# Two cross-attention layers with normalisation, feed-forward and routed experts

A Trainium2 kernel in raw Bass, and a series of changes to it. Each change is traced through the code, then its result is given.

Each `attention` pass runs 16 batches of 12 key tiles, with one program per engine and only semaphores ordering the engines. The sync engine loads `land` and `nat`; the scalar engine makes the high parts, and the pool and vector engines subtract to get the low parts (`clo`, `qlo`, `nlo`, `plo`) for split-precision matmuls. The tensor engine forms scores up to `LAG` tiles ahead, accumulates values in `psO`, and closes a batch through `sums`, the vector engine's `invert`, `spread` and `normalise`. In the first pass it also runs 73 side jobs per batch for the following batch, alternating between two PSUM banks, so that job k waits for the consumer of job k - 2. `batches` unrolls batches 0, 1, 14 and 15 and loops over the rest two at a time.

## The inputs

The reference program's inputs, by name, type and shape:

~~~text
x: float32 [16, 56, 256]
ctx_1024: float32 [16, 1500, 128]
mask_BxS2_bf1: bool [16, 1500]
L0_xattn_Wq: float32 [256, 2048]
L0_xattn_Wk: float32 [128, 1024]
L0_xattn_Wv: float32 [128, 1024]
L0_xattn_Wo: float32 [2048, 256]
L0_ffn_factors: float32 [8, 256, 256]
L0_ffn_bias: float32 [256]
L1_xattn_Wq: float32 [256, 2048]
L1_xattn_Wk: float32 [128, 2048]
L1_xattn_Wv: float32 [128, 2048]
L1_xattn_Wo: float32 [2048, 256]
L1_xattn_gq: float32 [128]
L1_xattn_gk: float32 [128]
L1_ffn_w_router: float32 [256, 16]
L1_ffn_we1: float32 [16, 256, 128]
L1_ffn_we3: float32 [16, 256, 128]
L1_ffn_we2: float32 [16, 128, 256]
L1_ffn_ws1: float32 [256, 512]
L1_ffn_ws3: float32 [256, 512]
L1_ffn_ws2: float32 [512, 256]
~~~

## The kernel

This version passes the check below. Parts that the changes do not touch are left out, as marked.

~~~python
from collections import namedtuple
from contextlib import ExitStack
import concourse.bass as bass
from concourse import mybir
F32 = mybir.dt.float32
F32R = mybir.dt.float32r
BF16 = mybir.dt.bfloat16
U8 = mybir.dt.uint8
ALU = mybir.AluOpType
ACT = mybir.ActivationFunctionType
AX = mybir.AxisListType
B, QS, D = 16, 56, 256
S, C = 1500, 128
H, HD, G0 = 16, 128, 8
KT, NT = 125, 12
QW, HALF = H * QS, H * QS // 2
TT, NTT = 112, 8
KC = D // 128
RANK, E, HS = 8, 16, 512
NEXP = E + HS // 128
TOPK = 4
LN_EPS = 1e-5
RMS_EPS = 1e-5
MASKED = 32768.0
SCALE = float(HD) ** -0.5
MC, NMC = 500, 3
QBLK = 8
NG = 4
DVE_G = 3
STEPS = ["MMMMMA"] * 3 + ["MMMNNA"] * 3 + ["NNNNNA"] * 2 + ["TNNNNNA"] + ["NNNNNA"] * 3
SIDE = "".join(STEPS)
NSIDE = len(SIDE)
STEP_AT = [sum(len(x) for x in STEPS[:t]) for t in range(NT + 1)]
SIDE_V = sum(x != "A" for x in SIDE)
SIDE_A = SIDE.count("A")
assert (SIDE.count("M"), SIDE.count("N"), SIDE_A) == (QBLK * NMC, NT * DVE_G, NT) and NSIDE % 2 == 1
def need(eng, sem, value):
    if isinstance(value, int) and value <= 0:
        return
    eng.wait_ge(sem, value)
def side_number(k):
    return SIDE[:k].count(SIDE[k])
def side_done(s, batch, k):
    if SIDE[k] == "A":
        return s.side_act, SIDE_A * batch + SIDE[:k + 1].count("A")
    return s.side_dve, SIDE_V * batch + sum(x != "A" for x in SIDE[:k + 1])
def layer_norm_vector(dve, m, s):
    for j in range(NTT):
        dve.bn_stats(m.stats[:, j, :], m.x[:, j, :]).then_inc(s.ln_stats, 1)
    dve.wait_ge(s.ln_stats, NTT)
    for j in range(NTT):
        dve.bn_aggr(m.meanvar[:, j, :], m.stats[:, j, :]).then_inc(s.ln_aggr, 1)
    dve.wait_ge(s.ln_aggr, NTT)
    dve.tensor_scalar(m.vareps[:, :], m.meanvar[:, :, 1], LN_EPS, None, ALU.add).then_inc(s.ln_var, 1)
# ... lines 55 to 60 left out
def layer_norm_scalar(act, m, s):
    act.wait_ge(s.ln_var, 1)
    act.activation(m.std[:, :], m.vareps[:, :], ACT.Sqrt).then_inc(s.ln_std, 1)
LN_SEMAPHORES = ["ln_stats", "ln_aggr", "ln_var", "ln_std", "ln_rstd", "xn"]
def semaphores(sem, tag, names):
    return namedtuple("Semaphores", names)(*[sem(f"{tag}_{n}") for n in names])
# ... lines 67 to 69 left out
    def __init__(self, jobs, sems, count=8):
        self.jobs, self.sems, self.count = jobs, sems, count
    def number(self, n):
        return sum(j[0] == self.jobs[n][0] for j in self.jobs[:n + 1])
    def wait_free(self, pe, n):
        if n >= self.count:
            pe.wait_ge(self.sems[self.jobs[n - self.count][0]], self.number(n - self.count))
def before_attention(nc, m, a, tag, sem):
# ... lines 78 to 85 left out
    with ExitStack() as ctx:
        sb = lambda n, sh, dt: ctx.enter_context(nc.sbuf_tensor(f"{tag}_{n}", sh, dt))
        bk = [ctx.enter_context(nc.psum_tensor(f"{tag}_bk{i}", [128, 512], F32)) for i in range(8)]
# ... lines 89 to 98 left out
        def _(sp):
            sp.dma_start(wqT[:, :, :], a.wqT0).then_inc(s.ld_w0, 16)
            sp.dma_start(wkT0[:, :, :], a.wkT0).then_inc(s.ld_w0, 16)
            sp.dma_start(m.x[:, :, :], a.x).then_inc(s.ld_x, 16)
            sp.dma_start(wkT1[:, :, :], a.wkT1).then_inc(s.ld_w1, 16)
            sp.dma_start(wk1[:, :], a.wk1).then_inc(s.ld_w1, 16)
            sp.dma_start(masku[:, :, :], a.mask_cols).then_inc(s.ld_mask, 16)
            sp.dma_start(m.ident[:, :], a.ident).then_inc(s.ld_const, 16)
            sp.dma_start(m.diag[:, :], a.diag).then_inc(s.ld_const, 16)
            sp.dma_start(m.row_of[:, :, :], a.row_of).then_inc(s.ld_const, 16)
            sp.dma_start(m.pick[:, :, :], a.pick).then_inc(s.ld_const, 16)
        @block.scalar
        def _(act):
# ... lines 112 to 114 left out
            for n, (who, kind, i) in enumerate(jobs):
                bank = bk[n % 8]
                if kind == "fold":
                    act.wait_ge(s.ready, n + 1)
                    act.activation(fold[:, 2 * i:2 * i + 2, :, :], bank[:, :], ACT.Copy, scale=SCALE).then_inc(s.on_act, 1)
                elif kind == "gram":
                    act.wait_ge(s.ready, n + 1)
                    act.activation(m.norm_hi[:, 512 * i:512 * i + 512], bank[:, :], ACT.Copy).then_inc(s.g_hi, 1)
                elif kind == "turn":
                    act.wait_ge(s.ready, n + 1)
                    act.activation(m.xnT[:, i // 2, HALF * (i % 2):HALF * (i % 2) + HALF], bank[:, 0:HALF],
                                   ACT.Copy).then_inc(s.on_act, 1)
                elif who == "act":
                    act.wait_ge(s.ready, n + 1)
                    h, half = i // 2, i % 2
# ... lines 130 to 132 left out
        def _(dve):
# ... lines 134 to 146 left out
            for n, (who, kind, i) in enumerate(jobs):
                bank = bk[n % 8]
                if who != "dve":
                    continue
                dve.wait_ge(s.ready, n + 1)
                if kind == "gram":
                    dve.wait_ge(s.g_hi, i + 1)
                    cols = slice(512 * i, 512 * i + 512)
                    dve.tensor_tensor(m.norm_lo[:, cols], bank[:, :], m.norm_hi[:, cols].bitcast(F32),
                                      ALU.subtract).then_inc(s.on_dve, 1)
                elif kind == "valid":
                    dve.tensor_scalar(m.valid[:, :], bank[:, 0:B], 1.0, None, ALU.min).then_inc(s.on_dve, 1)
                else:
# ... lines 160 to 163 left out
        def _(pe):
            for n, (who, kind, i) in enumerate(jobs):
                bank = bk[n % 8]
                banks.wait_free(pe, n)
                if kind == "fold":
                    if i == 0:
                        pe.wait_ge(s.ld_w0, 32)
                    for c in range(4):
                        h, kc = 2 * i + c // 2, c % 2
                        last = pe.matmul(bank[:, 128 * c:128 * c + 128], wqT[:, h, 128 * kc:128 * kc + 128],
                                         wkT0[:, h // 2, :], start=True, stop=True)
                elif kind == "gram":
                    if i == 0:
                        pe.wait_ge(s.ld_w1, 32)
                    for c in range(4):
                        h = 4 * i + c
                        last = pe.matmul(bank[:, 128 * c:128 * c + 128], wkT1[:, h, :], wkT1[:, h, :],
                                         start=True, stop=True)
                elif kind == "valid":
                    pe.wait_ge(s.mcount, 2)
                    pe.wait_ge(s.const, 1)
                    last = pe.matmul(bank[:, 0:B], m.ones[0:KT, :], msum[:, :], start=True, stop=True)
                elif kind == "turn":
                    if i == 0:
                        pe.wait_ge(s.ld_const, 64)
# ... lines 189 to 201 left out
def attention(nc, m, a, tag, sem, first):
    s = semaphores(sem, tag, [
        "ld_land", "ld_nat", "ld_mask", "ctx_hi", "ctx_lo", "q_hi", "q_lo", "nat_hi", "nat_lo", "xq", "mask_row",
        "scores", "scaled", "probs", "p_hi", "p_lo0", "p_lo1", "pv", "acc", "den", "inv", "spread", "o_raw", "o_done",
        "side_pe", "side_dve", "side_act", "negmax", "rk_pre", "dve_passed", "pool_passed"])
    consumed = s.probs if first else s.scaled
    LAG = 1 if first else 2
    NP = 2 if first else 3
    POOL_LO = NT // 2 if first else 0
    with ExitStack() as ctx:
        sb = lambda n, sh, dt: ctx.enter_context(nc.sbuf_tensor(f"{tag}_{n}", sh, dt))
        psum = lambda n, sh: ctx.enter_context(nc.psum_tensor(f"{tag}_{n}", sh, F32))
# ... lines 214 to 221 left out
        P = [sb(f"probs{i}", [KT, QW], F32) for i in range(NP)]
# ... lines 223 to 241 left out
        def slot_of(par, t):
            return (par, 1 - par)[t] if first and t < 2 else (par + 1 + t) % 2 if first else t % 2
        def norm_slot(par):
            return slots[:, par, :, :] if first else norm_banks[:, :, :]
        def low_done(eng, b, t):
            if POOL_LO:
                eng.wait_ge((s.p_lo0, s.p_lo1)[t % 2], POOL_LO * b + t // 2 + 1)
            else:
                eng.wait_ge(s.p_lo1, NT * b + t + 1)
        def batches(eng, body):
            body(0, 0, True, True)
            body(1, 1, True, True)
            with eng.Fori(1, B // 2 - 1) as i:
                body(2 * i, 0, True, True)
                body(2 * i + 1, 1, True, True)
            body(B - 2, 0, True, False)
            body(B - 1, 1, False, False)
        def ahead(b, par, t, nxt):
            if t + LAG < NT:
                return [(b, par, t + LAG)]
            return [(b + 1, 1 - par, t + LAG - NT)] if nxt else []
        @block.sync
        def _(sp):
            def load_land(b):
                need(sp, s.ctx_lo, b)
                sp.dma_start(land[:, :], a.ctxT[:, bass.ds(b, 1), :]).then_inc(s.ld_land, 16)
            def load_nat(b, par):
                if first:
                    need(sp, s.side_dve, SIDE_V * b)
                else:
                    need(sp, s.nat_lo, b)
                sp.dma_start(nat[:, :, :], a.ctxN[bass.ds(b, 1), :, :, :]).then_inc(s.ld_nat, 16)
            def load_mask(b):
                need(sp, s.mask_row, b)
                sp.dma_start(masku[:, :], a.mask[bass.ds(b, 1), :].to_broadcast([TT, S])).then_inc(s.ld_mask, 16)
            def body(b, par, nxt, nxt2):
                if nxt:
                    load_nat(b + 1, 1 - par)
                if nxt2:
                    load_land(b + 2)
                    if first:
                        load_mask(b + 2)
            load_land(0)
            load_nat(0, 0)
            if first:
                load_mask(0)
            load_land(1)
            if first:
                load_mask(1)
            batches(sp, body)
        @block.scalar
        def _(act):
            def high_parts(b, par):
                act.wait_ge(s.ld_land, 16 * (b + 1))
                need(act, s.scores, NT * (b - 1))
                act.activation(chi[par][:, :], land[:, :], ACT.Copy).then_inc(s.ctx_hi, 1)
                act.activation(qhi[par][:, :], m.qs[:, bass.ds(b, 1), :, :].rearrange("p o h q -> p (o h q)"),
                               ACT.Copy).then_inc(s.q_hi, 1)
            def nat_high(b, par):
                act.wait_ge(s.ld_nat, 16 * (b + 1))
                need(act, s.pv, NT * (b - 1))
                act.activation(nhi[par][:, :, :], nat[:, :, :], ACT.Copy).then_inc(s.nat_hi, 1)
            def norms(b, par, k):
                t = side_number(k)
                act.wait_ge(s.side_pe, NSIDE * b + k + 1)
                if t == 0:
                    need(act, s.rk_pre, 2 * b)
                bank = side[(k + par) % 2]
                for c in range(4):
                    sq = bank[0:KT, 128 * c:128 * c + 128]
                    last = act.activation(sq, sq, ACT.Square, accum_out=msqa[:, t, c:c + 1])
                last.then_inc(s.side_act, 1)
# ... lines 314 to 333 left out
            def values_out(b):
                act.wait_ge(s.pv, NT * b + NT)
                dst = m.qs[:, bass.ds(b, 1), :, :].rearrange("p o (a h) q -> p (o a) (h q)", a=2)
                if first:
                    act.activation(dst, psO[:, :, 0:HALF], ACT.Copy, scale=m.valid[:, bass.ds(b, 1)]).then_inc(s.o_raw, 1)
                else:
                    act.activation(dst, psO[:, :, 0:HALF], ACT.Copy).then_inc(s.o_raw, 1)
            def body(b, par, nxt, nxt2):
                for t in range(NT):
                    if t == NT - LAG and nxt2:
                        high_parts(b + 2, par)
                    for tile in ahead(b, par, t, nxt):
                        exp(*tile)
                    if nxt and t == 1:
                        nat_high(b + 1, 1 - par)
                    if first and nxt:
                        for k in range(STEP_AT[t], STEP_AT[t + 1]):
                            if SIDE[k] == "A":
                                norms(b + 1, 1 - par, k)
                values_out(b)
# ... lines 354 to 357 left out
            if first:
                for k in range(NSIDE):
                    if SIDE[k] == "A":
                        norms(0, 0, k)
            for t in range(LAG):
# ... lines 363 to 365 left out
        def _(pool):
            def low_parts(b, par):
                pool.wait_ge(s.ctx_hi, b + 1)
                pool.tensor_tensor(clo[par][:, :], land[:, :], chi[par][:, :].bitcast(F32), ALU.subtract).then_inc(s.ctx_lo, 1)
                if first:
                    pool.wait_ge(s.q_hi, b + 1)
                    pool.tensor_tensor(qlo[par][:, :], m.qs[:, bass.ds(b, 1), :, :].rearrange("p o h q -> p (o h q)"),
                                       qhi[par][:, :].bitcast(F32), ALU.subtract).then_inc(s.q_lo, 1)
            def nat_low(b, par):
                pool.wait_ge(s.nat_hi, b + 1)
                pool.tensor_tensor(nlo[par][:, :, :], nat[:, :, :], nhi[par][:, :, :].bitcast(F32),
                                   ALU.subtract).then_inc(s.nat_lo, 1)
            def mask_row(b):
                pool.wait_ge(s.ld_mask, 16 * (b + 1))
                if not (isinstance(b, int) and b == 0):
                    q, v = side_done(s, b - 1, SIDE.rindex("M"))
                    pool.wait_ge(q, v)
                pool.sem_inc(s.pool_passed, 1)
                pool.tensor_scalar(mrow[:, :], masku[:, :], MASKED, -MASKED, ALU.mult, ALU.add).then_inc(s.mask_row, 1)
            def prob_low(b, par, t):
                pool.wait_ge(s.p_hi, NT * b + t + 1)
                pool.tensor_tensor(plo[t % NP][:, :], P[t % NP][:, :], phi[t % NP][:, :].bitcast(F32),
                                   ALU.subtract).then_inc(s.p_lo0, 1)
            def add(b, par, t):
                pool.wait_ge(s.probs, NT * b + t + 1)
                if t == 1:
                    need(pool, s.den, b)
                    pool.tensor_tensor(acc[:, :], P[0][:, :], P[1][:, :], ALU.add).then_inc(s.acc, 1)
                else:
                    pool.wait_ge(s.acc, (NT - 1) * b + t - 1)
                    pool.tensor_tensor(acc[:, :], acc[:, :], P[t % NP][:, :], ALU.add).then_inc(s.acc, 1)
            def body(b, par, nxt, nxt2):
                for t in range(NT):
                    if POOL_LO and t % 2 == 0:
                        prob_low(b, par, t)
                    if t > 0:
                        add(b, par, t)
                    if t == 3 and nxt and first:
                        nat_low(b + 1, 1 - par)
                    if t == 8 and first and nxt2:
                        mask_row(b + 2)
                if nxt2:
                    low_parts(b + 2, par)
            low_parts(0, 0)
            if first:
                nat_low(0, 0)
                mask_row(0)
            low_parts(1, 1)
            if first:
                mask_row(1)
            batches(pool, body)
        @block.vector
        def _(dve):
            def max_chunk(b, par, k):
                i = side_number(k)
                j, c = i // NMC, i % NMC
                dve.wait_ge(s.side_pe, NSIDE * b + k + 1)
                if i == 0:
                    dve.wait_ge(s.mask_row, b + 1)
                    need(dve, s.negmax, b)
                bank = side[(k + par) % 2][0:TT, 0:MC]
                dve.sem_inc(s.dve_passed, 1)
                dve.tensor_tensor_reduce(bank, bank, mrow[:, MC * c:MC * c + MC], 1.0, -3.0e38, ALU.add, ALU.max,
                                         mx[:, j, c:c + 1]).then_inc(s.side_dve, 1)
                if i == QBLK * NMC - 1:
                    q, v = side_done(s, b, k)
                    dve.wait_ge(q, v)
                    dve.tensor_reduce(negmax[:, :], mx[:, :, :], AX.X, ALU.max, negate=True).then_inc(s.negmax, 1)
            def spread_shift(b, par, k):
                dve.wait_ge(s.side_pe, NSIDE * b + k + 1)
                need(dve, s.scores, NT * (b - 1))
                src = side[(k + par) % 2][0:QBLK, 0:TT].unsqueeze(1).to_broadcast([QBLK, QBLK, TT])
                dve.tensor_tensor(shift[par][:, :].rearrange("p (j c) -> p j c", c=TT), src,
                                  m.diag[:, :].rearrange("p (j c) -> p j c", c=TT), ALU.mult).then_inc(s.side_dve, 1)
            def norms(b, par, k):
                i = side_number(k)
                t, g = i // DVE_G, i % DVE_G
                if i == 0:
                    dve.wait_ge(s.nat_lo, b + 1)
                    dve.scalar_tensor_tensor(nat[:, :, :], nat[:, :, :], 2.0, nhi[par][:, :, :].bitcast(F32),
                                             ALU.mult, ALU.subtract).then_inc(s.xq, 1)
# ... lines 447 to 454 left out
                last.then_inc(s.side_dve, 1)
            def side_job(b, par, k):
                {"M": max_chunk, "N": norms, "T": spread_shift}[SIDE[k]](b, par, k)
            def norms_out(b):
                dve.wait_ge(s.side_dve, SIDE_V * (b + 1))
                dve.wait_ge(s.side_act, SIDE_A * (b + 1))
                dst = m.rk[:, bass.ds(b, 1), :, :].rearrange("p o t h -> p (o t) h")
                dve.tensor_scalar(dst[:, :, 0:12], msq[:, :, :], 1.0 / HD, RMS_EPS, ALU.mult, ALU.add).then_inc(s.rk_pre, 1)
                dve.tensor_scalar(dst[:, :, 12:16], msqa[:, :, :], 1.0 / HD, RMS_EPS, ALU.mult, ALU.add).then_inc(s.rk_pre, 1)
            def scale_scores(b, par, t):
                dve.wait_ge(s.scores, NT * b + t + 1)
                need(dve, s.probs, NT * b + t - 1)
                src = slots[0:KT, slot_of(par, t), :, 0:HALF].rearrange("p a (h q) -> p a h q", q=QS)
                rk = m.rk[:, bass.ds(b, 1), t, :].rearrange("p o (a h) -> p (o a) h", a=2).unsqueeze(3)
                dve.tensor_tensor(scaled[t % 2][:, :].rearrange("p (a h q) -> p a h q", a=2, q=QS), src,
                                  rk.to_broadcast([KT, 2, H // 2, QS]), ALU.mult).then_inc(s.scaled, 1)
            def prob_low(b, par, t):
                dve.wait_ge(s.p_hi, NT * b + t + 1)
                dve.tensor_tensor(plo[t % NP][:, :], P[t % NP][:, :], phi[t % NP][:, :].bitcast(F32),
                                  ALU.subtract).then_inc(s.p_lo1, 1)
            def nat_low(b, par):
                dve.wait_ge(s.nat_hi, b + 1)
                dve.tensor_tensor(nlo[par][:, :, :], nat[:, :, :], nhi[par][:, :, :].bitcast(F32),
                                  ALU.subtract).then_inc(s.nat_lo, 1)
            def query_low(b, par):
                dve.wait_ge(s.q_hi, b + 1)
                dve.tensor_tensor(qlo[par][:, :], m.qs[:, bass.ds(b, 1), :, :].rearrange("p o h q -> p (o h q)"),
                                  qhi[par][:, :].bitcast(F32), ALU.subtract).then_inc(s.q_lo, 1)
            def invert(b, par):
                dve.wait_ge(s.den, b + 1)
                dve.reciprocal(inv[:, :], norm_slot(par)[0:QBLK, 0, 0:TT]).then_inc(s.inv, 1)
            def normalise(b, par):
                dve.wait_ge(s.spread, b + 1)
                dve.wait_ge(s.o_raw, b + 1)
                o = m.qs[:, bass.ds(b, 1), :, :].rearrange("p o (a h) q -> p (o a) (h q)", a=2)
                dve.tensor_tensor(o, norm_slot(par)[:, :, 0:HALF], o, ALU.mult).then_inc(s.o_done, 1)
            def body(b, par, nxt, nxt2):
                start = isinstance(b, int) and b == 0
                for t in range(NT):
                    if not first:
                        for tile in ahead(b, par, t, nxt):
                            scale_scores(*tile)
                    if t == 0 and not start:
                        invert(b - 1, par)
                    if t == 1 and not start:
                        normalise(b - 1, par)
                    if POOL_LO:
                        if t % 2:
                            prob_low(b, par, t)
                    elif t < NT - 1:
                        prob_low(b, par, t + 1)
                    elif nxt:
                        prob_low(b + 1, 1 - par, 0)
                    if not first and nxt and t == 4:
                        nat_low(b + 1, 1 - par)
                    if first and nxt:
                        for k in range(STEP_AT[t], STEP_AT[t + 1]):
                            if SIDE[k] != "A":
                                side_job(b + 1, 1 - par, k)
                if not first and nxt2:
                    query_low(b + 2, par)
                if first and nxt:
                    norms_out(b + 1)
            if first:
                for k in range(NSIDE):
                    if SIDE[k] != "A":
                        side_job(0, 0, k)
                norms_out(0)
            else:
                nat_low(0, 0)
                query_low(0, 0)
                query_low(1, 1)
                for t in range(LAG):
                    scale_scores(0, 0, t)
                prob_low(0, 0, 0)
            batches(dve, body)
            invert(B - 1, 0)
            normalise(B - 1, 0)
        @block.tensor
        def _(pe):
            def scores_half(b, par, t, half):
                slot = slot_of(par, t)
                if half == 0:
                    if t == 0:
                        pe.wait_ge(s.ctx_lo, b + 1)
                        pe.wait_ge(s.q_lo, b + 1)
                        if first:
                            pe.wait_ge(*side_done(s, b, SIDE.index("T")))
                    if not first:
                        need(pe, consumed, NT * b + t - 1)
                    elif t < 3:
                        need(pe, consumed, NT * b + (t - 1 if t != 2 else 2))
                    elif t == 3:
                        need(pe, s.o_done, b)
                    else:
                        pe.wait_ge(consumed, NT * b + t - 1)
                keys = slice(KT * t, KT * t + KT)
                cols = slice(HALF * half, HALF * half + HALF)
                out = slots[0:KT, slot, half, 0:HALF]
                pe.matmul(out, clo[par][:, keys], qhi[par][:, cols], start=True, stop=False)
                pe.matmul(out, chi[par][:, keys], qlo[par][:, cols], start=False, stop=False)
                last = pe.matmul(out, chi[par][:, keys], qhi[par][:, cols], start=False, stop=not first)
                if first:
                    last = pe.matmul(out, m.ones8[:, :], shift[par][:, cols], start=False, stop=True)
                if half == 1:
                    last.then_inc(s.scores, 1)
            def values_half(b, par, t, half):
                if half == 0:
                    low_done(pe, b, t)
                    pe.wait_ge(s.p_hi, NT * b + t + 1)
                    if t == 0:
                        pe.wait_ge(s.nat_lo, b + 1)
                        need(pe, s.o_raw, b)
                cols = slice(HALF * half, HALF * half + HALF)
                out = psO[:, half, 0:HALF]
                pe.matmul(out, nlo[par][:, t, :], phi[t % NP][:, cols], start=t == 0, stop=False)
                pe.matmul(out, nhi[par][:, t, :], plo[t % NP][:, cols], start=False, stop=False)
                last = pe.matmul(out, nhi[par][:, t, :], phi[t % NP][:, cols], start=False, stop=t == NT - 1)
                if half == 1:
                    last.then_inc(s.pv, 1)
            def sums(b, par):
                pe.wait_ge(s.acc, (NT - 1) * (b + 1))
                if first:
                    pe.wait_ge(consumed, NT * B if isinstance(b, int) and b == B - 1 else NT * (b + 1) + 1)
                need(pe, s.o_done, b)
                for j in range(QBLK):
                    last = pe.matmul(norm_slot(par)[0:QBLK, 0, 0:TT], m.row_of[0:KT, j, :], acc[:, TT * j:TT * j + TT],
                                     start=j == 0, stop=j == QBLK - 1)
                last.then_inc(s.den, 1)
            def spread(b, par):
                pe.wait_ge(s.inv, b + 1)
                for j in range(QBLK):
                    last = pe.matmul(norm_slot(par)[:, j // 4, TT * (j % 4):TT * (j % 4) + TT], m.pick[:, j, :], inv[:, :],
                                     start=True, stop=True)
                last.then_inc(s.spread, 1)
            def side_job(b, par, k):
                kind, i = SIDE[k], side_number(k)
                bank = side[(k + par) % 2]
                if k == 0:
                    pe.wait_ge(s.ctx_hi, b + 1)
                    pe.wait_ge(s.q_hi, b + 1)
                if k >= 2:
                    pe.wait_ge(*side_done(s, b, k - 2))
                elif not (isinstance(b, int) and b == 0):
                    pe.wait_ge(*side_done(s, b - 1, k - 2 + NSIDE))
                if kind == "M":
                    j, c = i // NMC, i % NMC
                    last = pe.matmul(bank[0:TT, 0:MC], qhi[par][:, TT * j:TT * j + TT], chi[par][:, MC * c:MC * c + MC],
                                     start=True, stop=True)
                elif kind == "T":
                    pe.wait_ge(s.negmax, b + 1)
                    last = pe.transpose(bank[0:QBLK, 0:TT], negmax[:, :], m.ident[0:TT, 0:TT])
                else:
                    t, g = (i // DVE_G, i % DVE_G) if kind == "N" else (i, DVE_G)
                    keys, cols = slice(KT * t, KT * t + KT), slice(512 * g, 512 * g + 512)
                    if kind == "A":
                        if t == 0:
                            pe.wait_ge(s.ctx_lo, b + 1)
                        pe.matmul(bank[0:KT, :], clo[par][:, keys], m.norm_hi[:, cols], start=True, stop=False)
                    pe.matmul(bank[0:KT, :], chi[par][:, keys], m.norm_lo[:, cols], start=kind == "N", stop=False)
                    last = pe.matmul(bank[0:KT, :], chi[par][:, keys], m.norm_hi[:, cols], start=False, stop=True)
                last.then_inc(s.side_pe, 1)
            def body(b, par, nxt, nxt2):
                start = isinstance(b, int) and b == 0
                for t in range(NT):
                    jobs = list(range(STEP_AT[t], STEP_AT[t + 1])) if first and nxt else []
                    def side_jobs(count):
                        for k in jobs[:count]:
                            side_job(b + 1, 1 - par, k)
                        del jobs[:count]
                    for half in range(2):
                        for tile in ahead(b, par, t, nxt):
                            scores_half(*tile, half)
                        if half == 1 and t == 0 and not start:
                            sums(b - 1, par)
                        if half == 1 and t == 1 and not start:
                            spread(b - 1, par)
                        side_jobs(1 + half)
                    values_half(b, par, t, 0)
                    side_jobs(1)
                    values_half(b, par, t, 1)
                    side_jobs(len(jobs))
            if first:
                for k in range(NSIDE):
                    side_job(0, 0, k)
            for t in range(LAG):
                for half in range(2):
                    scores_half(0, 0, t, half)
            batches(pe, body)
            sums(B - 1, 0)
            spread(B - 1, 0)
def between_layers(nc, m, a, tag, sem):
    s1 = semaphores(sem, tag + "1", LN_SEMAPHORES)
    s2 = semaphores(sem, tag + "2", LN_SEMAPHORES)
    s = semaphores(sem, tag, ["ld_x", "ld_wv", "ld_wo", "ld_fac", "ld_bias", "ld_wq", "ld_wk", "ld_g", "ready", "on_act", "on_dve", "fac",
                 "gain", "rk_std", "rk_inv", "q", "sq", "ms", "std", "rinv", "qn", "qf", "q_out", "bias"])
    jobs = [("act", "vo", i) for i in range(8)]
    jobs += [("act", "outT", i) for i in range(4)]
    jobs += [("dve", "out", i) for i in range(4)]
    jobs += [("act", "turn", i) for i in range(4)]
    jobs += [("dve", "ffn", j) for j in range(NTT)]
    jobs += [("act", "turn2", i) for i in range(4)]
    banks = Banks(jobs, {"act": s.on_act, "dve": s.on_dve})
    with ExitStack() as ctx:
        sb = lambda n, sh, dt: ctx.enter_context(nc.sbuf_tensor(f"{tag}_{n}", sh, dt))
        bk = [ctx.enter_context(nc.psum_tensor(f"{tag}_bk{i}", [128, 512], F32)) for i in range(8)]
# ... lines 661 to 675 left out
        NQ = 2 * H
        first_q = len(jobs)
        @block.sync
        def _(sp):
            sp.dma_start(wvT[:, :, :], a.wvT0).then_inc(s.ld_wv, 16)
            sp.dma_start(m.x[:, :, :], a.x).then_inc(s.ld_x, 16)
            sp.dma_start(wo[:, :, :], a.wo0).then_inc(s.ld_wo, 16)
            sp.dma_start(fac[:, :, :, :], a.factors).then_inc(s.ld_fac, 16)
            sp.dma_start(bias[:, :], a.bias.to_broadcast([TT, D])).then_inc(s.ld_bias, 16)
            sp.dma_start(wq[:, :, :], a.wq1).then_inc(s.ld_wq, 16)
            sp.dma_start(wkT[:, :, :], a.wkT1).then_inc(s.ld_wk, 16)
            sp.dma_start(gains[:, :], a.gains).then_inc(s.ld_g, 16)
        @block.scalar
        def _(act):
            for n, (who, kind, i) in enumerate(jobs):
                if kind == "turn" and i == 0:
                    layer_norm_scalar(act, m, s1)
                    act.activation(m.rk[:, :, :, :], m.rk[:, :, :, :], ACT.Sqrt).then_inc(s.rk_std, 1)
                if kind == "turn2" and i == 0:
                    layer_norm_scalar(act, m, s2)
                if who != "act":
                    continue
                bank = bk[n % 8]
                act.wait_ge(s.ready, n + 1)
                if kind == "vo":
                    act.activation(vo[:, 2 * i:2 * i + 2, :], bank[:, :], ACT.Copy).then_inc(s.on_act, 1)
                elif kind == "outT":
                    act.activation(yT[:, i // 2, HALF * (i % 2):HALF * (i % 2) + HALF], bank[:, 0:HALF],
                                   ACT.Copy).then_inc(s.on_act, 1)
# ... lines 705 to 723 left out
        def _(dve):
# ... lines 725 to 729 left out
            for n, (who, kind, i) in enumerate(jobs):
                bank = bk[n % 8]
                if kind == "turn" and i == 0:
                    dve.wait_ge(s.on_dve, 4)
                    layer_norm_vector(dve, m, s1)
# ... lines 735 to 739 left out
                    dve.reciprocal(m.rk[:, :, :, :], m.rk[:, :, :, :]).then_inc(s.rk_inv, 1)
                if kind == "turn2" and i == 0:
                    dve.wait_ge(s.on_dve, 4 + NTT)
                    layer_norm_vector(dve, m, s2)
                if who != "dve":
                    continue
                dve.wait_ge(s.ready, n + 1)
                if kind == "out":
# ... lines 748 to 763 left out
        def _(pe):
            for n, (who, kind, i) in enumerate(jobs):
                bank = bk[n % 8]
                banks.wait_free(pe, n)
                if kind == "vo":
# ... lines 769 to 771 left out
                    for c in range(2):
                        last = pe.matmul(bank[:, D * c:D * c + D], wvT[:, i, :], wo[:, 2 * i + c, :], start=True, stop=True)
                elif kind == "outT":
                    if i == 0:
                        pe.wait_ge(s.on_act, 8)
                    for h in range(H):
                        last = pe.matmul(bank[:, 0:HALF], vo[:, h, 128 * (i // 2):128 * (i // 2) + 128],
                                         m.qs[:, 8 * (i % 2):8 * (i % 2) + 8, h, :], start=h == 0, stop=h == H - 1)
                elif kind == "out":
                    if i == 0:
                        pe.wait_ge(s.on_act, 12)
                    for c in range(4):
                        j = 2 * i + c // 2
                        last = pe.transpose(bank[0:TT, 128 * c:128 * c + 128], yT[:, c % 2, TT * j:TT * j + TT], m.ident[:, :])
                elif kind in ("turn", "turn2"):
                    if i == 0:
                        pe.wait_ge(s1.xn if kind == "turn" else s2.xn, NTT)
# ... lines 789 to 821 left out
def after_attention(nc, m, a, out, tag, sem):
# ... lines 823 to 830 left out
    with ExitStack() as ctx:
        sb = lambda n, sh, dt: ctx.enter_context(nc.sbuf_tensor(f"{tag}_{n}", sh, dt))
        bk = [ctx.enter_context(nc.psum_tensor(f"{tag}_bk{i}", [128, 512], F32)) for i in range(8)]
# ... lines 834 to 853 left out
        def experts(eng, body):
            body(0, 0)
            body(1, 1)
            with eng.Fori(1, NEXP // 2) as i:
                body(2 * i, 0)
                body(2 * i + 1, 1)
        @block.sync
        def _(sp):
            sp.dma_start(wvT[:, :, :], a.wvT1).then_inc(s.ld_wv, 16)
            sp.dma_start(wo[:, :, :], a.wo1).then_inc(s.ld_wo, 16)
            sp.dma_start(wr[:, :, :], a.w_router).then_inc(s.ld_r, 16)
            sp.dma_start(tri[:, :, :], a.tri.to_broadcast([TT, E, E])).then_inc(s.ld_r, 16)
            def body(e, par):
                need(sp, s.y, 4 * (e - 1))
                sp.dma_start(we[par][:, :], a.experts[bass.ds(e, 1), :, :]).then_inc((s.ld_e0, s.ld_e1)[par], 16)
            experts(sp, body)
            sp.wait_ge(s.add, NTT * NEXP)
            sp.dma_start(out, m.x[:, :, :]).then_inc(s.st_out, 16)
            sp.wait_ge(s.st_out, 16)
        @block.scalar
        def _(act):
            for n, (who, kind, i) in enumerate(jobs):
                if kind == "turn" and i == 0:
                    layer_norm_scalar(act, m, s)
                if who != "act":
                    continue
                bank = bk[n % 8]
                act.wait_ge(s.ready, n + 1)
                if kind == "vo":
                    act.activation(vo[:, 2 * i:2 * i + 2, :], bank[:, :], ACT.Copy).then_inc(s.on_act, 1)
                elif kind == "outT":
                    act.activation(yT[:, i // 2, HALF * (i % 2):HALF * (i % 2) + HALF], bank[:, 0:HALF],
                                   ACT.Copy).then_inc(s.on_act, 1)
# ... lines 887 to 891 left out
            def body(e, par):
                for half in range(2):
                    act.wait_ge(s.h1, 2 * e + half + 1)
                    need(act, s.hid, 2 * e + half - 1)
                    act.activation(silu[half][:, :], bk[half][:, 0:HALF], ACT.Silu).then_inc(s.silu, 1)
            experts(act, body)
        @block.vector
        def _(dve):
            for n, (who, kind, i) in enumerate(jobs):
                bank = bk[n % 8]
                if kind == "turn" and i == 0:
                    dve.wait_ge(s.on_dve, 4)
                    layer_norm_vector(dve, m, s)
                if who != "dve":
                    continue
                dve.wait_ge(s.ready, n + 1)
                if kind == "out":
# ... lines 909 to 1021 left out
def build(nc, a, out):
    with ExitStack() as ctx:
        sb = lambda n, sh, dt: ctx.enter_context(nc.sbuf_tensor(n, sh, dt))
        sem = lambda n: ctx.enter_context(nc.semaphore(n))
# ... lines 1026 to 1033 left out
        def with_norm_buffers(run, *args):
            with ExitStack() as inner:
                add = lambda n, sh: inner.enter_context(nc.sbuf_tensor(f"{args[0]}_{n}", sh, F32))
                if run is before_attention:
                    m.x = add("x", [TT, NTT, D])
                m.xn, m.xnT = add("xn", [TT, NTT, D]), add("xnT", [128, KC, QW])
                m.stats, m.meanvar = add("stats", [TT, NTT, 6]), add("meanvar", [TT, NTT, 2])
                m.vareps, m.std, m.rstd = add("vareps", [TT, NTT]), add("std", [TT, NTT]), add("rstd", [TT, NTT])
                run(*args[1:])
        with ExitStack() as only:
            for_first = lambda n, sh, dt: only.enter_context(nc.sbuf_tensor(n, sh, dt))
# ... lines 1045 to 1056 left out
def kernel(**inputs):
# ... lines 1058 to 1094 left out
    a = namedtuple("Arrays", list(arrays))(*[
        nc.dram_tensor(f"in_{n}", v.shape, _mybir.dt.from_np(v.dtype), kind="ExternalInput").ap()
        for n, v in arrays.items()])
    out = nc.dram_tensor("out_x", (112, 8, 256), F32, kind="ExternalOutput").ap()
# ... lines 1099 to 1102 left out
~~~

## The check

Each version is built for the chip and then run in the instruction-level simulator with its race detector on. The run must end, and the outputs must be finite and agree with the reference within bounds. A version can fail by a data race (a PSUM bank conflict among them), a semaphore race, a deadlock, NaN or inf, wrong values, a read of memory that it has not written, or a refusal by the build. The simulator fills memory that was never written with NaN and refuses most reads of bytes that still belong to an earlier tile.

## Change 1, to the kernel above

~~~diff
--- before.py
+++ after.py
@@ -27,7 +27,7 @@
 QBLK = 8
 NG = 4
 DVE_G = 3
-STEPS = ["MMMMMA"] * 3 + ["MMMNNA"] * 3 + ["NNNNNA"] * 2 + ["TNNNNNA"] + ["NNNNNA"] * 3
+STEPS = ["MMMMM"] * 2 + ["MMMMMA"] * 2 + ["MMMMNNA", "NNNNNA", "NNNNNAA", "TNNNNNA"] + ["NNNNNA"] * 2 + ["NNNNNAA", "NNNNA"]
 SIDE = "".join(STEPS)
 NSIDE = len(SIDE)
 STEP_AT = [sum(len(x) for x in STEPS[:t]) for t in range(NT + 1)]
@@ -400,18 +400,16 @@
                         prob_low(b, par, t)
                     if t > 0:
                         add(b, par, t)
-                    if t == 3 and nxt and first:
+                    if t == 0 and nxt:
+                        low_parts(b + 1, 1 - par)
+                    if t == 2 and nxt and first:
                         nat_low(b + 1, 1 - par)
                     if t == 8 and first and nxt2:
                         mask_row(b + 2)
-                if nxt2:
-                    low_parts(b + 2, par)
             low_parts(0, 0)
             if first:
                 nat_low(0, 0)
                 mask_row(0)
-            low_parts(1, 1)
-            if first:
                 mask_row(1)
             batches(pool, body)
         @block.vector
@@ -494,25 +492,29 @@
                     if not first:
                         for tile in ahead(b, par, t, nxt):
                             scale_scores(*tile)
+                    if first and t == 0 and nxt:
+                        side_job(b + 1, 1 - par, 0)
                     if t == 0 and not start:
                         invert(b - 1, par)
                     if t == 1 and not start:
                         normalise(b - 1, par)
-                    if POOL_LO:
-                        if t % 2:
-                            prob_low(b, par, t)
-                    elif t < NT - 1:
+                    if not first:
+                        if t < NT - 1:
+                            prob_low(b, par, t + 1)
+                        elif nxt:
+                            prob_low(b + 1, 1 - par, 0)
+                        if nxt and t == 3:
+                            nat_low(b + 1, 1 - par)
+                        if nxt and t == 6:
+                            query_low(b + 1, 1 - par)
+                        continue
+                    jobs = [k for k in range(STEP_AT[t], STEP_AT[t + 1]) if SIDE[k] != "A" and k > 0] if nxt else []
+                    for k in jobs[:-2]:
+                        side_job(b + 1, 1 - par, k)
+                    if t % 2 == 0:
                         prob_low(b, par, t + 1)
-                    elif nxt:
-                        prob_low(b + 1, 1 - par, 0)
-                    if not first and nxt and t == 4:
-                        nat_low(b + 1, 1 - par)
-                    if first and nxt:
-                        for k in range(STEP_AT[t], STEP_AT[t + 1]):
-                            if SIDE[k] != "A":
-                                side_job(b + 1, 1 - par, k)
-                if not first and nxt2:
-                    query_low(b + 2, par)
+                    for k in jobs[-2:]:
+                        side_job(b + 1, 1 - par, k)
                 if first and nxt:
                     norms_out(b + 1)
             if first:
@@ -523,7 +525,6 @@
             else:
                 nat_low(0, 0)
                 query_low(0, 0)
-                query_low(1, 1)
                 for t in range(LAG):
                     scale_scores(0, 0, t)
                 prob_low(0, 0, 0)
@@ -622,16 +623,16 @@
                         for k in jobs[:count]:
                             side_job(b + 1, 1 - par, k)
                         del jobs[:count]
+                    if t == 1 and not start:
+                        spread(b - 1, par)
                     for half in range(2):
                         for tile in ahead(b, par, t, nxt):
                             scores_half(*tile, half)
                         if half == 1 and t == 0 and not start:
                             sums(b - 1, par)
-                        if half == 1 and t == 1 and not start:
-                            spread(b - 1, par)
-                        side_jobs(1 + half)
+                        side_jobs(len(jobs) // (4 - half))
                     values_half(b, par, t, 0)
-                    side_jobs(1)
+                    side_jobs(len(jobs) // 2)
                     values_half(b, par, t, 1)
                     side_jobs(len(jobs))
             if first:
~~~

The change regroups `STEPS`, issues `low_parts` and `query_low` one batch later inside `body`, moves `spread` earlier, and interleaves `prob_low` with split side jobs on the vector engine. Two things are to be checked: whether every wait on `ctx_lo` and `q_lo` is met by a matching `low_parts` or `query_low` in time, and whether the new orders of `side_job`, `prob_low`, `invert` and `spread` leave no cycle of waits.

`low_parts` runs as `low_parts(0, 0)` and once per `body` at `t == 0` under `nxt`: 1 + 15 = 16 increments of `ctx_lo`, and of `q_lo` in the first pass. Batch b + 1's first "A" job is now in step 2 of `body(b)` and its `scores_half` in step 11 (10 in the second pass); both await b + 2, posted in pool step 0. `load_land(b + 2)` awaits the same count, so `land` is reloaded after its last read. In the second pass `query_low` stands at `t == 6`, ahead of the first `scale_scores` for batch b + 1 at t = 10.

In step 0 the tensor engine runs job 0, the second score half, `sums`, then jobs 1 to 4. The vector engine runs job 0, `invert`, jobs 1 and 2, `prob_low` of tile 1, jobs 3 and 4. Job 2 awaits only vector job 0, and `sums` awaits no vector work of this step, so `den` arrives.

Tile t + 1's scores precede `values_half` in step t, so `prob_low` finds them. `spread` opens step 1 needing only step 0's `inv`; `normalise` and tile 3's `o_done` wait come after. Every wait points backwards.

Verdict: it passes the check.

Result: the version passed the check.

## Change 2, to the kernel above

~~~diff
--- before.py
+++ after.py
@@ -266,10 +266,9 @@
                 need(sp, s.ctx_lo, b)
                 sp.dma_start(land[:, :], a.ctxT[:, bass.ds(b, 1), :]).then_inc(s.ld_land, 16)
             def load_nat(b, par):
+                need(sp, s.nat_lo, b)
                 if first:
                     need(sp, s.side_dve, SIDE_V * b)
-                else:
-                    need(sp, s.nat_lo, b)
                 sp.dma_start(nat[:, :, :], a.ctxN[bass.ds(b, 1), :, :, :]).then_inc(s.ld_nat, 16)
             def load_mask(b):
                 need(sp, s.mask_row, b)
~~~

The change makes `load_nat` wait on `nat_lo` in both attention passes, where the first pass previously waited on `side_dve` alone. Two things are to be checked: whether `nat_low` of the preceding batch can post `nat_lo` without anything queued behind that wait on the sync engine, and whether every read and write of `nat` in the first pass is finished before its reload.

In sync `body(b)`, `load_nat(b + 1, 1 - par)` now awaits `nat_lo` at b + 1. Batch 0's increment is `nat_low(0, 0)`; batch b's comes at `t == 3` of pool `body(b - 1)`. That call awaits `nat_hi` from `nat_high` at `t == 1`, which awaits `ld_nat` at 16(b + 1), a load sync queued one body earlier. What sync holds behind the new wait, `load_land(b + 2)` and `load_mask(b + 2)`, serves batch b + 2. The retained wait is also the stronger one: `side_dve` at 61(b + 1) includes batch b's `norms`, which first pass a `nat_lo` wait of b + 1. The second pass keeps its condition.

In the first pass `nat_high` reads `nat`, `nat_low` reads it after `nat_hi`, and `norms` rewrites it in place after `nat_lo`. That rewrite is queued ahead of the batch's 36 "N" increments, and the Trainium skill's PSUM page gives the vector engine a strict FIFO queue. `SIDE_V` is 24 + 1 + 36 = 61, so the full count covers every one of these before the reload.

Verdict: it passes the check.

Result: the version passed the check.

## Change 3, to the kernel above

~~~diff
--- before.py
+++ after.py
@@ -625,11 +625,11 @@
                     for half in range(2):
                         for tile in ahead(b, par, t, nxt):
                             scores_half(*tile, half)
-                        if half == 1 and t == 0 and not start:
-                            sums(b - 1, par)
-                        if half == 1 and t == 1 and not start:
-                            spread(b - 1, par)
                         side_jobs(1 + half)
+                    if t == 0 and not start:
+                        sums(b - 1, par)
+                    if t == 1 and not start:
+                        spread(b - 1, par)
                     values_half(b, par, t, 0)
                     side_jobs(1)
                     values_half(b, par, t, 1)
~~~

The change moves `sums` and `spread` on the tensor engine from the second half of their steps to after both halves and their side jobs, ahead of `values_half`. Two things are to be checked: whether the side jobs now ahead of `sums` can finish their waits while the vector engine's `invert` awaits `den`, and whether `spread` still precedes everything that depends on `o_done`.

In the first pass's `body(1)`, the tensor engine's step 0 now issues job 0 of batch 2 after the first score half, jobs 1 and 2 after the second, and only then `sums(0, 1)`. Jobs 0 and 1 wait on batch 1's jobs 71 and 72, consumed earlier. Job 2 waits on `side_done(s, b, k - 2)`, the vector engine's job 0 of batch 2: `side_dve` at 61 · 2 + 1 = 123, where two finished batches give 122.

The vector engine in step 0 of `body(1)` reaches `invert(b - 1, par)` before any side job, and waits for `den` at 1. `den` is 0, because `body(0)` skips `sums` under `not start`, and its first increment is `sums(0, 1)`, behind job 2. So job 2 waits for vector job 0, that job for `invert`, `invert` for `sums`, and `sums` for job 2.

`spread` stays in step 1, ahead of tile 3's `o_done` wait in step 2. It would close a second circle: job 8 awaits vector job 6, which stands behind `normalise`, which awaits `spread`. Step 0 stops first.

Verdict: it deadlocks.

Result: the version deadlocked.

~~~text
DeadlockException: Deadlock detected!
simulate(): machine quiescent with 10 timeline(s) still parked — deadlock:
  Core 0: PE waits for DVE, DVE waits for PE.
  The program has branches, so an instruction said to be still to come may never run.
  Core 0: PE is stuck at I-4804 (Matmult, kernel.py:602): l0_side_dve (Sem145) is 122 and must be >= 123. DVE I-12388 (ISA, kernel.py:428) would add 1, but comes 4 instructions after I-2647, where DVE is stuck; 243 more instructions would add to it.
  Core 0: DVE is stuck at I-2647 (Reciprocal, kernel.py:485): l0_den (Sem139) is 0 and must be >= 1. PE I-4814 (Matmult, kernel.py:581) would add 1, but comes 9 instructions after I-4804, where PE is stuck; 5 more instructions would add to it.
[cut]
~~~
